# A change to a kernel

A Trainium2 kernel in Tile for eight cores. Each change is traced through the code before it is run; then its result is given, and at the end why.

## The inputs

From the reference program:

~~~python
kernel_name = 'mk_prb_d1_jaxref_r4_a7467f'
~~~

The reference program's inputs, by name, type and shape, before any split over the cores:

~~~text
L0_attn_x: bfloat16 [4, 1024, 512]
L0_attn_qkv_w: bfloat16 [1536, 512]
L0_attn_qkv_norm_w: bfloat16 [512]
L0_attn_proj_w: bfloat16 [512, 512]
L0_attn_proj_norm_w: bfloat16 [512]
L0_attn_norm_w: bfloat16 [512]
L0_attn_s: bfloat16 [16]
L0_ffn_w_gate: bfloat16 [2048, 512]
L0_ffn_w_up: bfloat16 [2048, 512]
L0_ffn_w_down: bfloat16 [512, 2048]
~~~

## The kernel

This version passes the check below.

~~~python
from concourse import mybir
import concourse.bass as bass
from concourse.libnrt import PhysicalAddress
from concourse.replica_groups import (
    get_dma_mask_from_physical,
    logical_to_physical_core_id,
)
BF = mybir.dt.bfloat16
F32 = mybir.dt.float32
ACT = mybir.ActivationFunctionType
ALU = mybir.AluOpType
AX = mybir.AxisListType
G8 = [list(range(8))]
ALL = ("core_a", "core_b", "hbm")
EPS = 1.1920928955078125e-07
def input_shard_spec():
    return {
        "L0_attn_x": (("core_a", "core_b"), "hbm", None),
        "L0_attn_qkv_w": (("core_a", "core_b"), "hbm"),
        "L0_attn_proj_w": (ALL, None),
        "L0_attn_qkv_norm_w": ("hbm",),
        "L0_ffn_w_gate": (ALL, None),
        "L0_ffn_w_up": (ALL, None),
        "L0_ffn_w_down": (None, ALL),
    }
def kernel(tc, ins, outs):
    with (
        tc.sbuf_pool(name="sb", bufs=1) as sb,
        tc.sbuf_pool(name="wk", bufs=3) as wk,
        tc.psum_pool(name="ps", bufs=1) as ps,
        tc.manual_schedule(),
    ):
        _body(tc, ins, outs, sb, wk, ps)
def _body(tc, ins, outs, sb, wk, ps):
    nc = tc.nc
    x = ins["L0_attn_x"]
    out = outs[0]
    wg, wu, wd = ins["L0_ffn_w_gate"], ins["L0_ffn_w_up"], ins["L0_ffn_w_down"]
    wq, wp = ins["L0_attn_qkv_w"], ins["L0_attn_proj_w"]
    s_in = ins["L0_attn_s"]
    PE, V, S, P = nc.tensor, nc.vector, nc.scalar, nc.gpsimd
    def T(shape, dt, name, tag=None):
        return sb.tile(shape, dt, name=name, tag=tag or name)
    def MM(dt=F32, n=512):
        return ps.tile([128, n], dt, name="mm", tag="mm", bufs=4)
    def SC(dt=F32):
        return ps.tile([128, 512], dt, name="sc", tag="sc", bufs=4)
    g_nat = [T([128, 512], BF, f"g_nat{j}", f"qT{j}") for j in range(2)]
    u_nat = T([128, 512], BF, "u_nat", "qT2")
    u_blk = T([128, 4, 2, 64], BF, "u_blk", "qT3")
    a_all = T([128, 1024], BF, "a_all", "y10")
    p_blk = T([128, 2, 4, 32], BF, "p_blk")
    d_blk = T([128, 16, 64], BF, "d_blk", "y11")
    wg2, wu2 = (w.rearrange("(p j) c -> j p c", j=2) for w in (wg, wu))
    x_sb = [T([128, 512], BF, f"x_sb{t}") for t in range(4)]
    def load_x(eng, t):
        eng.dma_start(out=x_sb[t][:], in_=x[0, t * 128:(t + 1) * 128, :])
    load_x(nc.sync, 0)
    nc.scalar.dma_start(out=g_nat[0][:], in_=wg2[0])
    load_x(nc.sync, 1)
    load_x(nc.scalar, 2)
    load_x(nc.sync, 3)
    nc.sync.dma_start(out=u_nat[:], in_=wu2[0])
    nc.sync.dma_start(out=g_nat[1][:], in_=wg2[1])
    s_bc = T([128, 16], BF, "s_bc")
    s_pg = T([128, 4], BF, "s_pg")
    qnw = T([128, 2], BF, "qnw")
    nwp = T([128, 2, 4], BF, "nwp")
    def late_loads():
        qs = wq.rearrange("(m j) (b f) -> b j m f", j=32, b=4)
        for b in range(4):
            nc.sync.dma_start(out=a_all[32 * b:32 * b + 32, 0:768].rearrange("p (m f) -> p m f", m=12), in_=qs[b])
        nc.sync.dma_start(out=a_all[:, 768:], in_=wp[:, :].flatten().rearrange("(p f) -> p f", p=128))
        nc.sync.dma_start(out=qnw[:], in_=ins["L0_attn_qkv_norm_w"][:].rearrange("(p k) -> p k", p=128))
        nc.sync.dma_start(out=s_bc[:], in_=s_in[:].unsqueeze(0).broadcast_to([128, 16]))
        for i in range(4):
            src = s_in[:].rearrange("(g i) -> i g", i=4)[i:i + 1, :].broadcast_to([32, 4])
            nc.sync.dma_start(out=s_pg[32 * i:32 * i + 32, :], in_=src)
        for w, name in enumerate(("L0_attn_norm_w", "L0_attn_proj_norm_w")):
            nw = ins[name][:].rearrange("(g i e) -> g e i", g=4, i=4)
            for g in range(4):
                nc.sync.dma_start(out=nwp[32 * g:32 * g + 32, w], in_=nw[g])
        us = wu2[1].rearrange("(a j) (h b f) -> b h j a f", a=4, h=2, b=4)
        ds = wd.rearrange("(m j) (b f) -> b j m f", j=32, b=4)
        for b in range(4):
            for h in range(2):
                nc.sync.dma_start(out=u_blk[32 * b:32 * b + 32, :, h], in_=us[b, h])
        ps = wp.rearrange("(m j) (b f) -> b j m f", j=32, b=4)
        for b in range(4):
            for m in range(2):
                nc.sync.dma_start(out=p_blk[32 * b:32 * b + 32, m].rearrange("p k i -> p (k i)"), in_=ps[b][:, m])
        for b in range(4):
            nc.sync.dma_start(out=d_blk[32 * b:32 * b + 32], in_=ds[b])
    GW = [T([128, 8, 512], BF, f"GW{j}") for j in range(2)]
    UW = [T([128, 8, 512], BF, f"UW{j}") for j in range(2)]
    AW = T([128, 8, 2, 384], BF, "AW")
    PW = T([128, 8, 4, 64], BF, "PW")
    DW = T([128, 8, 2, 512], BF, "DW")
    ST = T([128, 8, 2], F32, "ST")
    FG = T([128, 9, 128], BF, "FG")
    O = [T([128, 8, 512], BF, f"O{t}") for t in range(4)]
    ident = T([128, 128], BF, "ident")
    ones = T([128, 128], BF, "ones")
    V.memset(ones[:], 1.0)
    P.affine_select(ident[:], ones[:], [[-1, 128]], ALU.is_equal, 0.0, base=0, channel_multiplier=1)
    warm = T([128, 512], BF, "warm")
    V.memset(warm[:], 0.0)
    wact = T([128, 1], F32, "wact")
    S.activation(wact[:], ones[:, 0:1], ACT.Sqrt)
    epsv = T([128, 1], F32, "epsv")
    V.memset(epsv[:], 1e-5)
    nhalf = T([128, 4], F32, "nhalf")
    V.memset(nhalf[:], -0.5)
    V.memset(FG[:, 0], 0.0)
    Sl = T([128, 4, 4, 32], F32, "Sl")
    Sin = T([128, 4, 32], F32, "Sin")
    pid = V.partition_id()
    slot = V.snap((pid & 1) * pid)
    coll = tc.collective(
        replica_groups=G8,
        shared_outs=[b[:] for b in (*GW, *UW, AW, PW, DW, ST, FG)],
        sems=9,
    )
    cc = coll.__enter__()
    sem = cc.sems
    def gather(dst, src, k):
        inc = cc.remote_dma_broadcast_einops(dst, src, remote_sem=sem[k], repeat="R p f -> S p R f")
        return k, inc, dst
    def arrived(h):
        k, inc, dst = h
        cc.wait_inc(sem[k], inc, acquire=[dst])
    def both(h1, h2, *dst):
        assert h1[0] == h2[0]
        cc.wait_inc(sem[h1[0]], h1[1] + h2[1], acquire=list(dst))
    def trans(blocks, pt):
        for i, b in enumerate(blocks):
            PE.transpose(pt[:, i * 128:(i + 1) * 128], b, ident[:])
        return pt
    def ktiles(t):
        v = t[:].rearrange("p (h i k) -> p h k i", h=2, k=2)
        return [v[:, k // 2, k % 2] for k in range(4)]
    gT = [T([128, 512], BF, f"gT{j}") for j in range(2)]
    uT = [T([128, 512], BF, f"uT{j}", f"uT{j}") for j in range(2)]
    dT = T([128, 2, 512], BF, "dT")
    xT = T([128, 4, 512], BF, "xT")
    mv = T([128, 4, 2], F32, "mv")
    std = T([128, 4], F32, "std")
    rstd = T([128, 4], F32, "rstd")
    xn = [T([128, 512], BF, f"xn{t}", f"v2{t}") for t in range(4)]
    def warmup(n):
        p = MM()
        for _ in range(n):
            PE.matmul(p[:, 0:256], warm[:, 0:128], warm[:, 0:256], start=True, stop=True)
    def bn(t):
        bs = wk.tile([128, 6], F32, name="bs", tag="bs", bufs=4)
        V.bn_stats(bs[:], x_sb[t][:])
        return bs
    def stdv(lo, hi):
        S.activation(std[:, lo:hi], mv[:, lo:hi, 1], ACT.Sqrt, bias=epsv[:, 0:1])
    def recip(lo, hi):
        V.reciprocal(rstd[:, lo:hi], std[:, lo:hi])
    def xnorm(t):
        V.tensor_scalar(xn[t][:], x_sb[t][:], mv[:, t, 0:1], rstd[:, t:t + 1], ALU.subtract, ALU.mult)
    def xevac(eng, t, pt):
        eng(xT[:, :, t * 128:(t + 1) * 128], pt[:].rearrange("p (k c) -> p k c", k=4))
    warmup(8)
    b0 = bn(0)
    V.bn_aggr(mv[:, 0], b0[:])
    pga = trans(ktiles(g_nat[0])[0:2], SC(BF))
    S.copy(gT[0][:, 0:256], pga[:, 0:256])
    stdv(0, 1)
    pgb = trans(ktiles(g_nat[0])[2:4], SC(BF))
    S.copy(gT[0][:, 256:512], pgb[:, 0:256])
    S.copy(a_all[0:1, 0:1], ones[0:1, 0:1])
    late_loads()
    warmup(5)
    hG0a = gather(GW[0][:, :, 0:256], gT[0][:, 0:256], 0)
    hG0b = gather(GW[0][:, :, 256:512], gT[0][:, 256:512], 1)
    b1 = bn(1)
    recip(0, 1)
    V.bn_aggr(mv[:, 1], b1[:])
    stdv(1, 2)
    sq = T([128, 512], BF, "sq", "vN3")
    ssq = T([128, 1], F32, "ssq")
    S.activation(sq[:], x_sb[3][:], ACT.Copy, scale=1.0 / 512, accum_out=mv[:, 3, 0:1])
    S.activation(sq[:], x_sb[3][:], ACT.Square, scale=-1.0, bias=mv[:, 3, 0:1], accum_out=ssq[:])
    xnorm(0)
    px0 = trans(ktiles(xn[0]), SC(BF))
    recip(1, 2)
    xnorm(1)
    xevac(V.tensor_copy, 0, px0)
    xevac(S.copy, 1, trans(ktiles(xn[1]), SC(BF)))
    pu0 = trans(ktiles(u_nat), SC(BF))
    pg1 = trans(ktiles(g_nat[1]), SC(BF))
    b2 = bn(2)
    V.tensor_scalar(mv[:, 3, 1:2], ssq[:], 1.0 / 512, None, ALU.mult)
    V.bn_aggr(mv[:, 2], b2[:])
    stdv(2, 4)
    V.tensor_copy(uT[0][:], pu0[:])
    S.copy(gT[1][:], pg1[:])
    S.activation(wact[:], ones[:, 0:1], ACT.Silu)
    recip(2, 4)
    xnorm(2)
    xnorm(3)
    sil = [[None] * 8 for j in range(2)]
    gu = [[T([128, 512], BF, f"gu{j}_{r}") for r in range(8)] for j in range(2)]
    def gate_mm(j, r, p, lo, hi, ks=range(4), first=True):
        for k in ks:
            PE.matmul(p[:, lo:hi], GW[j][:, r, k * 128:(k + 1) * 128], xT[:, k, lo:hi], start=first and k == 0, stop=k == 3)
    def gate_silu(j, r, p):
        sil[j][r] = wk.tile([128, 512], BF, name="sil", tag="sil", bufs=9)
        S.activation(sil[j][r][:], p[:], ACT.Silu)
    def gate(j, r):
        p = MM()
        gate_mm(j, r, p, 0, 512)
        gate_silu(j, r, p)
    def up_mm(j, r, p):
        for k in range(4):
            PE.matmul(p[:], UW[j][:, r, k * 128:(k + 1) * 128], xT[:, k], start=k == 0, stop=k == 3)
    def up(j, r, p=None):
        if p is None:
            p = SC() if j and r < 4 else MM()
            up_mm(j, r, p)
        V.tensor_tensor(gu[j][r][:], p[:], sil[j][r][:], ALU.mult)
    arrived(hG0a)
    arrived(hG0b)
    pgs = [MM() for _ in range(4)] + [SC() for _ in range(2)]
    for r in range(6):
        gate_mm(0, r, pgs[r], 0, 128, (0, 1))
    for r in range(6):
        gate_mm(0, r, pgs[r], 128, 256, (0, 1), False)
    gate_mm(0, 0, pgs[0], 0, 256, (2, 3))
    xevac(V.tensor_copy, 2, trans(ktiles(xn[2]), SC(BF)))
    gate_mm(0, 1, pgs[1], 0, 256, (2, 3))
    xevac(V.tensor_copy, 3, trans(ktiles(xn[3]), SC(BF)))
    gate_mm(0, 2, pgs[2], 0, 256, (2, 3))
    gate_mm(0, 3, pgs[3], 0, 256, (2, 3))
    gate_mm(0, 4, pgs[4], 0, 256, (2, 3))
    gate_mm(0, 5, pgs[5], 0, 256, (2, 3))
    asum = T([128, 2], F32, "asum")
    V.tensor_reduce(asum[:, 0:1], a_all[:, 0:768], AX.X, ALU.add, apply_absolute_value=True)
    V.tensor_reduce(asum[:, 1:2], a_all[:, 768:], AX.X, ALU.add, apply_absolute_value=True)
    hST = gather(ST[:], asum[:], 3)
    hU0 = gather(UW[0][:], uT[0][:], 2)
    hG1 = gather(GW[1][:], gT[1][:], 4)
    for r in range(6):
        gate_mm(0, r, pgs[r], 256, 512)
        gate_silu(0, r, pgs[r])
    rt = T([128, 4], F32, "rt")
    r2 = T([128, 4], F32, "r2")
    tmp4 = T([128, 4], F32, "tmp4")
    V.tensor_tensor(tmp4[:], rstd[:], rstd[:], ALU.mult)
    V.tensor_tensor(tmp4[:], tmp4[:], mv[:, :, 1], ALU.mult)
    V.tensor_scalar(tmp4[:], tmp4[:], EPS, None, ALU.add)
    P.tensor_tensor(rt[:], tmp4[:], nhalf[:], ALU.pow)
    P.tensor_tensor(r2[:], rt[:], rt[:], ALU.mult)
    diff = T([128, 128], F32, "diff")
    P.iota(diff[:], [[1, 128]], base=0, channel_multiplier=-1, allow_small_or_imprecise_dtypes=True)
    tau = T([128, 128], F32, "tau")
    P.iota(tau[:], [[1, 128]], base=0, channel_multiplier=0, allow_small_or_imprecise_dtypes=True)
    rev = T([128, 1], F32, "rev")
    P.iota(rev[:], [[0, 1]], base=128, channel_multiplier=-1, allow_small_or_imprecise_dtypes=True)
    sneg_bc = T([128, 16], F32, "sneg_bc")
    V.tensor_scalar(sneg_bc[:], s_bc[:], -1.0, None, ALU.mult)
    V.tensor_scalar(diff[:], diff[:], 0.0, None, ALU.max)
    md = [T([128, 2, 4, 128], F32, f"md{i}", ("o2", "oS")[i]) for i in range(2)]
    for g in range(4):
        P.tensor_tensor(md[g // 2][:, g % 2], diff[:].unsqueeze(1).broadcast_to([128, 4, 128]),
                        sneg_bc[:, 4 * g:4 * g + 4].unsqueeze(2).broadcast_to([128, 4, 128]), ALU.mult)
    P.memset(Sl[:, 0], 0.0)
    arrived(hST)
    st_sum = T([128, 2], F32, "st_sum")
    st_hi = T([128, 2], BF, "st_hi")
    st_lo = T([128, 2], BF, "st_lo")
    V.tensor_reduce(st_sum[:], ST[:].rearrange("p r c -> p c r"), AX.X, ALU.add)
    V.tensor_copy(st_hi[:], st_sum[:])
    V.tensor_tensor(st_lo[:], st_sum[:], st_hi[:], ALU.subtract)
    gate(0, 6)
    psb = SC()
    PE.matmul(psb[:, 0:2], ones[:], st_hi[:], start=True, stop=False)
    PE.matmul(psb[:, 0:2], ones[:], st_lo[:], start=False, stop=True)
    mw = T([128, 2], F32, "mw")
    V.tensor_scalar(mw[:, 0:1], psb[:, 0:1], 1.0 / (1536 * 512), 1e-5, ALU.mult, ALU.max)
    V.tensor_scalar(mw[:, 1:2], psb[:, 1:2], 1.0 / (512 * 512), 1e-5, ALU.mult, ALU.max)
    thr = T([128, 2, 2], F32, "thr")
    V.tensor_scalar(thr[:, 0], mw[:], 0.5, None, ALU.mult)
    V.tensor_scalar(thr[:, 1], mw[:], -0.5, None, ALU.mult)
    qn = T([128, 1024], BF, "qn", "y12")
    lt = T([128, 1024], BF, "lt", "y13")
    def ternary(src, lo, hi, c):
        V.tensor_scalar(lt[:, lo:hi], src, thr[:, 1, c:c + 1], None, ALU.is_lt)
        V.tensor_scalar(qn[:, lo:hi], src, thr[:, 0, c:c + 1], None, ALU.is_gt)
        V.tensor_tensor(qn[:, lo:hi], qn[:, lo:hi], lt[:, lo:hi], ALU.subtract)
    qnw_f = T([128, 2], F32, "qnw_f")
    V.tensor_copy(qnw_f[:], qnw[:])
    ternary(a_all[:, 0:768], 0, 768, 0)
    gate(0, 7)
    arrived(hU0)
    p00 = MM()
    up_mm(0, 0, p00)
    aT = T([128, 2, 384], BF, "aT")
    aB = T([128, 2, 384], BF, "aB", "wkv")
    V.transpose(aB[:].rearrange("p t (m j) -> p t m j", j=32), qn[:, 0:768].rearrange("p (m i t) -> p t m i", i=32, t=2))
    for k in range(2):
        V.tensor_scalar(aT[:, k], aB[:, k], qnw_f[:, k:k + 1], None, ALU.mult)
    hA = gather(AW[:].rearrange("p r k c -> p r (k c)"), aT[:].rearrange("p k c -> p (k c)"), 5)
    sneg_pg = T([128, 4], F32, "sneg_pg")
    V.tensor_scalar(sneg_pg[:], s_pg[:], -1.0, None, ALU.mult)
    lamr = T([128, 16], BF, "lamr")
    S.activation(lamr[:], sneg_bc[:], ACT.Exp, scale=rev[:, 0:1])
    lamT = T([128, 4], F32, "lamT")
    S.activation(lamT[:], sneg_pg[:], ACT.Exp, scale=128.0)
    lamTb = lamT[:].unsqueeze(2).broadcast_to([128, 4, 32])
    lamp = T([128, 4, 4], F32, "lamp")
    for c in range(4):
        S.activation(lamp[:, c], sneg_pg[:], ACT.Exp, scale=128.0 * c)
    lam = T([128, 4, 128], BF, "lam")
    for g in range(4):
        S.activation(lam[:, g], tau[:], ACT.Exp, scale=sneg_pg[:, g:g + 1])
    mask = T([128, 16, 128], BF, "mask")
    def causal(g):
        P.affine_select(mask[:, 4 * g:4 * g + 4], mask[:, 4 * g:4 * g + 4], [[0, 4], [1, 128]], ALU.is_ge, 0.0, base=0, channel_multiplier=-1)
    for g in range(4):
        S.activation(mask[:, 4 * g:4 * g + 4], md[g // 2][:, g % 2], ACT.Exp)
        causal(g)
    for r in range(8):
        up(0, r, None if r else p00)
    S.activation(wact[:], ones[:, 0:1], ACT.Silu)
    nw_f = T([128, 4], F32, "nw_f")
    V.tensor_copy(nw_f[:], nwp[:, 0])
    npw = T([128, 4], F32, "npw")
    V.tensor_tensor(npw[:], nwp[:, 0], nwp[:, 1], ALU.mult)
    qT = [T([128, 512], BF, f"qT{g}") for g in range(4)]
    q2T = [T([128, 512], BF, f"q2T{g}") for g in range(4)]
    kT = [T([128, 512], BF, f"kT{g}") for g in range(4)]
    vN = [T([128, 512], BF, f"vN{c}") for c in range(4)]
    v2 = [T([128, 512], BF, f"v2{c}") for c in range(4)]
    def qk(j):
        p = MM()
        for k in range(4):
            PE.matmul(p[:], AW[:, (j // 3) * 2 + k // 2, k % 2, (j % 3) * 128:(j % 3) * 128 + 128], xT[:, k], start=k == 0, stop=k == 3)
        return p
    arrived(hA)
    uT4 = uT[1][:].rearrange("p (h t a j) -> p h a t j", h=2, t=2, a=4)
    for h in range(2):
        V.transpose(uT4[:, h], u_blk[:, :, h].rearrange("p a (i t) -> p a t i", t=2))
    kB = T([128, 4, 4, 128], BF, "kB", "o2")
    kN = T([128, 4, 4, 4, 32], BF, "kN", "oS")
    kD = nc.dram_tensor("k_blocks", [128, 4, 4, 128], BF)
    for g in range(4):
        p = qk(4 + g)
        S.copy(kT[g][:], p[:])
        V.transpose(kB[:, g].rearrange("p b (c d) -> p b c d", c=4), kT[g][:].rearrange("p (c b t) -> p b c t", c=4, b=4))
        nc.sync.dma_start(out=kD[:, :, g], in_=kB[:, g])
    for b in range(4):
        nc.sync.dma_start(out=kN[32 * b:32 * b + 32], in_=kD[:, b].rearrange("(h t) g c -> t h (g c)", h=4))
    ternary(p_blk[:].rearrange("p m k i -> p (m k i)"), 768, 1024, 1)
    pT = T([128, 256], BF, "pT")
    V.transpose(pT[:].rearrange("p (k m j) -> p m k j", k=4, m=2), qn[:, 768:].rearrange("p (m k i) -> p m k i", m=2, k=4))
    V.transpose(dT[:].rearrange("p t (m j) -> p t m j", m=16), d_blk[:].rearrange("p m (i t) -> p t m i", t=2))
    for c in range(4):
        p = MM()
        for lo, hi, r0, m0 in ((0, 128, 4, 256), (128, 512, 6, 0)):
            for k in range(4):
                PE.matmul(p[:, lo:hi], xT[:, k, c * 128:(c + 1) * 128], AW[:, r0 + k // 2, k % 2, m0:m0 + hi - lo], start=k == 0, stop=k == 3)
        S.mul(vN[c][:], p[:], r2[:, c:c + 1])
        P.tensor_tensor(
            v2[c][:].rearrange("p (h e) -> p h e", h=16),
            vN[c][:].rearrange("p (h e) -> p h e", h=16),
            lamr[:].unsqueeze(2).broadcast_to([128, 16, 32]), ALU.mult)
    def q_group(g):
        p = qk(g)
        S.copy(qT[g][:], p[:])
        P.tensor_tensor(
            q2T[g][:].rearrange("p (c t) -> p c t", c=4), qT[g][:].rearrange("p (c t) -> p c t", c=4),
            lam[:, g].unsqueeze(1).broadcast_to([128, 4, 128]), ALU.mult)
    q_group(0)
    q_group(1)
    q_group(2)
    q_group(3)
    arrived(hG1)
    oS = T([128, 4, 512], BF, "oS")
    o2 = T([128, 4, 512], BF, "o2")
    w2 = [T([128, 512], BF, f"w2{i}", f"kT{i}") for i in range(4)]
    def score_mm(g):
        sc4 = [SC() for _ in range(4)]
        for c in range(4):
            for i in range(4):
                PE.matmul(
                    sc4[i][:, c * 128:(c + 1) * 128],
                    kT[g][32 * i:32 * i + 32, c * 128:(c + 1) * 128],
                    qT[g][32 * i:32 * i + 32, c * 128:(c + 1) * 128],
                    start=True, stop=True, tile_position=(32 * i, 0))
        return sc4
    def score_mask(g, i, sc):
        if g < 3:
            Pm = T([128, 512], BF, f"P{g}_{i}")
        else:
            Pm = T([128, 512], BF, f"P{g}_{i}", f"y1{i}")
        eng = V
        halves = 1
        if g == 3 and i in (0, 3) or g < 3 and i == 0:
            halves = 2 if (g, i) == (3, 0) else 1
            raw = T([128, 512], BF, f"raw{g}_{i}", f"gT{(g + (i > 0)) % 2}")
            n = 512 // halves
            for q in range(halves):
                S.copy(raw[:, q * n:q * n + n], sc[:, q * n:q * n + n])
            eng, sc = V if i else P, raw
        n = 4 // halves
        for q in range(halves):
            cols = slice(q * n * 128, (q + 1) * n * 128)
            eng.tensor_tensor(
                Pm[:, cols].rearrange("p (c t) -> p c t", c=n), sc[:, cols].rearrange("p (c t) -> p c t", c=n),
                mask[:, 4 * g + i].unsqueeze(1).broadcast_to([128, n, 128]), ALU.mult)
        return Pm
    def scores(g):
        sc4 = score_mm(g)
        return [score_mask(g, i, sc4[i]) for i in range(4)]
    def cross():
        po = [MM() for _ in range(4)]
        for c in range(4):
            cols = slice(c * 128, (c + 1) * 128)
            for g in range(4):
                for i in range(4):
                    PE.matmul(po[i][32 * g:32 * g + 32, cols], St[32 * i:32 * i + 32, c, g], q2T[g][32 * i:32 * i + 32, cols],
                              start=c == 0, stop=False, tile_position=(32 * i, 32 * g))
        return po
    def intra(i, p):
        for c in range(4):
            cols = slice(c * 128, (c + 1) * 128)
            for g in range(4):
                h = 4 * g + i
                PE.matmul(p[32 * g:32 * g + 32, cols], vN[c][:, 32 * h:32 * h + 32], Ps[g][i][:, cols],
                          start=False, stop=c == 3, tile_position=(0, 32 * g))
        S.activation(o2[:, i], p[:], ACT.Square)
        S.activation(w2[i][:], p[:], ACT.Square, scale=nw_f[:, i:i + 1])
        S.mul(oS[:, i], p[:], npw[:, i:i + 1])
    pkv = MM()
    for c in range(4):
        for g in range(4):
            for i in range(4):
                h = 4 * g + i
                PE.matmul(
                    pkv[32 * i:32 * i + 32, c * 128 + 32 * g:c * 128 + 32 * g + 32],
                    kN[:, i, g, c], v2[c][:, 32 * h:32 * h + 32],
                    start=True, stop=True, tile_position=(0, 32 * i))
    wkv = T([128, 4, 4, 32], F32, "wkv")
    pkv4 = pkv[:].rearrange("p (c g e) -> p c g e", c=4, g=4)
    V.tensor_tensor(wkv[:], pkv4, lamp[:, ::-1].unsqueeze(3).broadcast_to([128, 4, 4, 32]), ALU.mult)
    Fb = T([128, 128], BF, "Fb")
    with nc.allow_low_precision(reason="sum of four terms, rounded once to the bf16 payload"):
        V.tensor_reduce(Fb[:], wkv[:].rearrange("p c g e -> p (g e) c"), AX.X, ALU.add)
    hF = gather(FG[:, 1:9], Fb[:], 6)
    hU1 = gather(UW[1][:], uT[1][:], 8)
    hD = gather(DW[:].rearrange("p r k c -> p r (k c)"), dT[:].rearrange("p k c -> p (k c)"), 7)
    hP = gather(PW[:].rearrange("p r k c -> p r (k c)"), pT[:], 7)
    S.copy(Sl[:, 1:4], pkv4[:, 0:3])
    stmp = T([128, 4, 32], F32, "stmp")
    for c in range(2, 4):
        P.tensor_tensor(stmp[:], Sl[:, c - 1], lamTb, ALU.mult)
        P.tensor_tensor(Sl[:, c], Sl[:, c], stmp[:], ALU.add)
    Ps = [scores(0)]
    gate(1, 0)
    gate(1, 1)
    gate(1, 2)
    arrived(hF)
    Sd = T([128, 4, 4, 32], F32, "Sd", "wkv")
    fin = FG[:, bass.ds(slot, 1)].rearrange("p o (g e) -> p (o g) e", g=4)
    V.tensor_copy(Sin[:], fin)
    P.tensor_tensor(Sd[:], Sin[:].unsqueeze(1).broadcast_to([128, 4, 4, 32]), lamp[:].unsqueeze(3).broadcast_to([128, 4, 4, 32]), ALU.mult)
    St = T([128, 4, 4, 32], BF, "St")
    P.tensor_tensor(St[:], Sd[:], Sl[:], ALU.add)
    Ps.append(scores(1))
    gate(1, 3)
    gate(1, 4)
    Ps.append(scores(2))
    gate(1, 5)
    gate(1, 6)
    Ps.append(scores(3))
    gate(1, 7)
    arrived(hU1)
    up(1, 0)
    po = cross()
    for i in range(4):
        intra(i, po[i])
    for r in range(1, 8):
        up(1, r)
        if r in (3, 4, 5):
            V.tensor_tensor(o2[:, 0], o2[:, 0], o2[:, r - 2], ALU.add)
            P.tensor_tensor(w2[0][:], w2[0][:], w2[r - 2][:], ALU.add)
    both(hD, hP, DW[:], PW[:])
    coll.__exit__(None, None, None)
    coll = tc.collective(replica_groups=G8, shared_outs=[o[:] for o in O], sems=9)
    cc = coll.__enter__()
    sem = cc.sems
    m3 = T([128, 1], F32, "m3")
    V.tensor_tensor(m3[:], mw[:, 0:1], mw[:, 0:1], ALU.mult)
    V.tensor_tensor(m3[:], m3[:], mw[:, 0:1], ALU.mult)
    gt = T([128, 4], F32, "gt")
    V.tensor_scalar(gt[:], rt[:], m3[:, 0:1], 32.0 ** -0.5, ALU.mult, ALU.mult)
    g2 = T([128, 4], F32, "g2")
    V.tensor_tensor(g2[:], gt[:], gt[:], ALU.mult)
    pss = SC()
    for t in range(4):
        cols = slice(t * 128, (t + 1) * 128)
        PE.matmul(pss[:, 2 * t:2 * t + 1], o2[:, 0, cols], ones[:, 0:1], start=True, stop=True)
        PE.matmul(pss[:, 2 * t + 1:2 * t + 2], w2[0][:, cols], ones[:, 0:1], start=True, stop=True)
    ms = T([128, 4, 2], F32, "ms")
    V.tensor_scalar(ms[:].rearrange("p t c -> p (t c)"), pss[:, 0:8], 1.0 / 512, None, ALU.mult)
    t1 = T([128, 4], F32, "t1")
    V.tensor_tensor(t1[:], g2[:], ms[:, :, 0], ALU.mult)
    i1 = T([128, 4], F32, "i1")
    V.tensor_scalar(t1[:], t1[:], 1e-6, None, ALU.add)
    P.tensor_tensor(i1[:], t1[:], nhalf[:], ALU.pow)
    A1 = T([128, 4], F32, "A1")
    V.tensor_tensor(A1[:], gt[:], i1[:], ALU.mult)
    t2 = T([128, 4], F32, "t2")
    V.tensor_tensor(t2[:], A1[:], A1[:], ALU.mult)
    V.tensor_tensor(t2[:], t2[:], ms[:, :, 1], ALU.mult)
    i2 = T([128, 4], F32, "i2")
    V.tensor_scalar(t2[:], t2[:], EPS, None, ALU.add)
    P.tensor_tensor(i2[:], t2[:], nhalf[:], ALU.pow)
    B1 = T([128, 4], F32, "B1")
    V.tensor_tensor(B1[:], A1[:], i2[:], ALU.mult)
    V.tensor_scalar(B1[:], B1[:], mw[:, 1:2], None, ALU.mult)
    y1 = [T([128, 512], F32, f"y1{t}") for t in range(4)]
    def proj(t):
        p = SC()
        for k in range(4):
            PE.matmul(p[:].rearrange("p (q c) -> p q c", q=8), oS[:, k, t * 128:(t + 1) * 128],
                      PW[:, :, k], start=k == 0, stop=k == 3)
        V.scalar_tensor_tensor(y1[t][:], p[:], B1[:, t:t + 1], x_sb[t][:], ALU.mult, ALU.add)
    proj(0)
    proj(1)
    proj(2)
    proj(3)
    out_v = out.rearrange("b (h n p) d -> n p (b h) d", p=128, n=4)
    ot = [O[t][:, 0] for t in range(4)]
    every = [(0, 8)]
    split = [(0, 4), (4, 8)]
    pieces = [(t, lo, lo + 256, 1 + t, every) for t in range(2) for lo in (0, 256)]
    pieces += [(2, 0, 256, 3, every), (2, 256, 512, 4, every), (3, 0, 256, 5, split), (3, 256, 512, 7, split)]
    loc = sem[0]
    for b in (uT[1], dT, pT):
        P.memset(b[0:1, 0:1] if b is not dT else b[0:1, 0, 0:1], 0.0)
    cc.wait_entry_barrier(synchronizes=[o[:] for o in O])
    def down(t, lo, hi, k, groups):
        p = MM()
        c = 0
        for step in ((128, 64, 64) if (t, hi) == (3, 512) else (hi - lo,)):
            cols = slice(lo + c, lo + c + step)
            n = 0
            for j in range(2):
                for r in range(8):
                    PE.matmul(p[:, 0:step], gu[j][r][:, t * 128:(t + 1) * 128], DW[:, r, j, cols], start=n == 0, stop=n == 15)
                    n += 1
            V.tensor_tensor(ot[t][:, cols], p[:, 0:step], y1[t][:, cols], ALU.add)
            c += step
            if c < hi - lo:
                p = MM()
        for arm in tc.SwitchCoreId([mybir.EngineType.Pool, mybir.EngineType.SP], n=128):
            r = arm.logical % 8
            base = arm.logical - r
            tgt = logical_to_physical_core_id(base)
            pa = PhysicalAddress.from_phys(tgt)
            masks = [get_dma_mask_from_physical(logical_to_physical_core_id(base + q), tgt) for q in range(8)]
            if r:
                q = [a <= r < b for a, b in groups].index(True)
                cc.remote_dma(O[t][:, r, lo:hi], ot[t][:, lo:hi], remote_sem=sem[k + q], pid=pa.pnc, routing_id=pa.rid,
                              dma_engine_mask=masks[r], local_sem=loc)
                if t == 3 and hi == 512:
                    cc.wait_inc(loc, masks[r].bit_count() * len(pieces), acquire_for_writing=[o for o in ot], block_collective=True)
            else:
                last = (t, hi) == (3, 512)
                if last:
                    nc.sync.dma_start(out=out_v[t, :, 0:1, lo:hi], in_=O[t][:, 0:1, lo:hi])
                whole = t < 2
                for q, (a, b) in enumerate(groups if hi == 512 or not whole else ()):
                    total = sum(m.bit_count() for m in masks[max(a, 1):b])
                    first = 0 if whole else lo
                    cc.wait_inc(sem[k + q], total * (1 + whole), acquire=[O[t][:, max(a, 1):b, first:hi]])
                    a = max(a, int(last))
                    parts = ((a, 4), (4, b)) if t == 1 else ((a, b),)
                    for a, b in parts:
                        nc.sync.dma_start(out=out_v[t, :, a:b, first:hi], in_=O[t][:, a:b, first:hi])
    for piece in pieces:
        down(*piece)
    coll.__exit__(None, None, None)
~~~

## The check

Each version is built for the chip and then run in the instruction-level simulator with its race detector on. The run must end, and the outputs must be finite and agree with the reference within bounds. A version can fail by a data race, a semaphore race, a deadlock, NaN or inf, wrong values, a read of memory that it has not written, or a refusal by the build. The simulator fills memory that was never written with NaN and refuses most reads of bytes that still belong to an earlier tile. Tile gives a tile its slot at its first write; tiles of one tag take their slots in the order in which the code first writes them, while other ready work may be reordered; a deadlock over slots is found when the kernel is built. The race detector takes semaphore waits and drains, with what follows from them, as order. Queue order serves between TensorE's matmuls and transposes, except in the row-tile case below; on another engine it does not order a compute instruction's write after an earlier compute instruction's read, whatever the distance. It also counts as data races, when nothing orders them, two engines on one PSUM bank and 32-partition quadrant, reads included; two matmuls from different row tiles of one tiling mode into one bank and quadrant; and two Pool instructions in which different Q7 cores both read or both write the same 16 partitions, the cores being counted from each operand's start partition. A wait on an engine's compute instruction covers its earlier compute instructions. Most reads of SBUF or PSUM bytes last written under another tensor's name are refused, padding included.

## Change 1, to the kernel above

~~~diff
--- before.py
+++ after.py
@@ -53,8 +53,14 @@
     d_blk = T([128, 16, 64], BF, "d_blk", "y11")
     wg2, wu2 = (w.rearrange("(p j) c -> j p c", j=2) for w in (wg, wu))
     x_sb = [T([128, 512], BF, f"x_sb{t}") for t in range(4)]
+    turned = (1, 2)
     def load_x(eng, t):
-        eng.dma_start(out=x_sb[t][:], in_=x[0, t * 128:(t + 1) * 128, :])
+        if t in turned:
+            for j in range(2):
+                lo = t * 128 + 64 * (1 - j)
+                eng.dma_start(out=x_sb[t][64 * j:64 * j + 64, :], in_=x[0, lo:lo + 64, :])
+        else:
+            eng.dma_start(out=x_sb[t][:], in_=x[0, t * 128:(t + 1) * 128, :])
     load_x(nc.sync, 0)
     nc.scalar.dma_start(out=g_nat[0][:], in_=wg2[0])
     load_x(nc.sync, 1)
@@ -87,8 +93,7 @@
                 nc.sync.dma_start(out=u_blk[32 * b:32 * b + 32, :, h], in_=us[b, h])
         ps = wp.rearrange("(m j) (b f) -> b j m f", j=32, b=4)
         for b in range(4):
-            for m in range(2):
-                nc.sync.dma_start(out=p_blk[32 * b:32 * b + 32, m].rearrange("p k i -> p (k i)"), in_=ps[b][:, m])
+            nc.sync.dma_start(out=p_blk[32 * b:32 * b + 32].rearrange("p m k i -> p m (k i)"), in_=ps[b])
         for b in range(4):
             nc.sync.dma_start(out=d_blk[32 * b:32 * b + 32], in_=ds[b])
     GW = [T([128, 8, 512], BF, f"GW{j}") for j in range(2)]
@@ -262,7 +267,11 @@
     P.iota(rev[:], [[0, 1]], base=128, channel_multiplier=-1, allow_small_or_imprecise_dtypes=True)
     sneg_bc = T([128, 16], F32, "sneg_bc")
     V.tensor_scalar(sneg_bc[:], s_bc[:], -1.0, None, ALU.mult)
+    V.tensor_scalar(diff[64:128, 0:64], diff[64:128, 0:64], 128.0, None, ALU.add)
     V.tensor_scalar(diff[:], diff[:], 0.0, None, ALU.max)
+    rev_t = T([128, 1], F32, "rev_t")
+    V.tensor_scalar(rev_t[0:64], rev[0:64], -64.0, None, ALU.add)
+    V.tensor_scalar(rev_t[64:128], rev[64:128], 64.0, None, ALU.add)
     md = [T([128, 2, 4, 128], F32, f"md{i}", ("o2", "oS")[i]) for i in range(2)]
     for g in range(4):
         P.tensor_tensor(md[g // 2][:, g % 2], diff[:].unsqueeze(1).broadcast_to([128, 4, 128]),
@@ -308,6 +317,8 @@
     V.tensor_scalar(sneg_pg[:], s_pg[:], -1.0, None, ALU.mult)
     lamr = T([128, 16], BF, "lamr")
     S.activation(lamr[:], sneg_bc[:], ACT.Exp, scale=rev[:, 0:1])
+    lamr_t = T([128, 16], BF, "lamr_t")
+    S.activation(lamr_t[:], sneg_bc[:], ACT.Exp, scale=rev_t[:, 0:1])
     lamT = T([128, 4], F32, "lamT")
     S.activation(lamT[:], sneg_pg[:], ACT.Exp, scale=128.0)
     lamTb = lamT[:].unsqueeze(2).broadcast_to([128, 4, 32])
@@ -319,10 +330,15 @@
         S.activation(lam[:, g], tau[:], ACT.Exp, scale=sneg_pg[:, g:g + 1])
     mask = T([128, 16, 128], BF, "mask")
     def causal(g):
-        P.affine_select(mask[:, 4 * g:4 * g + 4], mask[:, 4 * g:4 * g + 4], [[0, 4], [1, 128]], ALU.is_ge, 0.0, base=0, channel_multiplier=-1)
+        for j in range(2):
+            m = mask[64 * j:64 * j + 64, 4 * g:4 * g + 4, 64 * j:64 * j + 64]
+            P.affine_select(m, m, [[0, 4], [1, 64]], ALU.is_ge, 0.0, base=0, channel_multiplier=-1)
     for g in range(4):
         S.activation(mask[:, 4 * g:4 * g + 4], md[g // 2][:, g % 2], ACT.Exp)
         causal(g)
+    lam_t = T([128, 4, 128], BF, "lam_t")
+    for j in range(2):
+        P.tensor_copy(lam_t[:, :, 64 * j:64 * j + 64], lam[:, :, 64 - 64 * j:128 - 64 * j])
     for r in range(8):
         up(0, r, None if r else p00)
     S.activation(wact[:], ones[:, 0:1], ACT.Silu)
@@ -367,13 +383,13 @@
         P.tensor_tensor(
             v2[c][:].rearrange("p (h e) -> p h e", h=16),
             vN[c][:].rearrange("p (h e) -> p h e", h=16),
-            lamr[:].unsqueeze(2).broadcast_to([128, 16, 32]), ALU.mult)
+            (lamr_t if c in turned else lamr)[:].unsqueeze(2).broadcast_to([128, 16, 32]), ALU.mult)
     def q_group(g):
         p = qk(g)
         S.copy(qT[g][:], p[:])
-        P.tensor_tensor(
-            q2T[g][:].rearrange("p (c t) -> p c t", c=4), qT[g][:].rearrange("p (c t) -> p c t", c=4),
-            lam[:, g].unsqueeze(1).broadcast_to([128, 4, 128]), ALU.mult)
+        q4, q24 = (a[g][:].rearrange("p (c t) -> p c t", c=4) for a in (qT, q2T))
+        for cs, l in ((slice(0, 4, 3), lam), (slice(1, 3), lam_t)):
+            P.tensor_tensor(q24[:, cs], q4[:, cs], l[:, g].unsqueeze(1).broadcast_to([128, 2, 128]), ALU.mult)
     q_group(0)
     q_group(1)
     q_group(2)
@@ -382,15 +398,20 @@
     oS = T([128, 4, 512], BF, "oS")
     o2 = T([128, 4, 512], BF, "o2")
     w2 = [T([128, 512], BF, f"w2{i}", f"kT{i}") for i in range(4)]
+    def seen(c, j):
+        if (c in turned) == (j == 1):
+            return 0, 128
+        return (64, 128) if j else (0, 64)
     def score_mm(g):
         sc4 = [SC() for _ in range(4)]
-        for c in range(4):
-            for i in range(4):
-                PE.matmul(
-                    sc4[i][:, c * 128:(c + 1) * 128],
-                    kT[g][32 * i:32 * i + 32, c * 128:(c + 1) * 128],
-                    qT[g][32 * i:32 * i + 32, c * 128:(c + 1) * 128],
-                    start=True, stop=True, tile_position=(32 * i, 0))
+        for c in (0, 1, 3, 2):
+            for j in ((1, 0) if c in turned else (0, 1)):
+                lo, hi = seen(c, j)
+                for i in range(4):
+                    rows = slice(32 * i, 32 * i + 32)
+                    PE.matmul(sc4[i][64 * j:64 * j + 64, c * 128 + lo:c * 128 + hi],
+                              kT[g][rows, c * 128 + 64 * j:c * 128 + 64 * j + 64], qT[g][rows, c * 128 + lo:c * 128 + hi],
+                              start=True, stop=True, tile_position=(32 * i, 64 * j))
         return sc4
     def score_mask(g, i, sc):
         if g < 3:
@@ -425,13 +446,18 @@
                     PE.matmul(po[i][32 * g:32 * g + 32, cols], St[32 * i:32 * i + 32, c, g], q2T[g][32 * i:32 * i + 32, cols],
                               start=c == 0, stop=False, tile_position=(32 * i, 32 * g))
         return po
-    def intra(i, p):
-        for c in range(4):
-            cols = slice(c * 128, (c + 1) * 128)
-            for g in range(4):
-                h = 4 * g + i
-                PE.matmul(p[32 * g:32 * g + 32, cols], vN[c][:, 32 * h:32 * h + 32], Ps[g][i][:, cols],
-                          start=False, stop=c == 3, tile_position=(0, 32 * g))
+    def intra(pair, po):
+        for ab in (pair, pair[::-1]):
+            for n, c in enumerate((0, 1, 3, 2)):
+                for j in ((1, 0) if c in turned else (0, 1)):
+                    i = ab[j]
+                    lo, hi = seen(c, j)
+                    for g in range(4):
+                        h = 4 * g + i
+                        PE.matmul(po[i][32 * g:32 * g + 32, c * 128 + lo:c * 128 + hi],
+                                  vN[c][64 * j:64 * j + 64, 32 * h:32 * h + 32], Ps[g][i][64 * j:64 * j + 64, c * 128 + lo:c * 128 + hi],
+                                  start=False, stop=n == 3 and ab is not pair, tile_position=(64 * j, 32 * g))
+    def squares(i, p):
         S.activation(o2[:, i], p[:], ACT.Square)
         S.activation(w2[i][:], p[:], ACT.Square, scale=nw_f[:, i:i + 1])
         S.mul(oS[:, i], p[:], npw[:, i:i + 1])
@@ -481,8 +507,10 @@
     arrived(hU1)
     up(1, 0)
     po = cross()
-    for i in range(4):
-        intra(i, po[i])
+    for pair in ((0, 1), (2, 3)):
+        intra(pair, po)
+        for i in pair:
+            squares(i, po[i])
     for r in range(1, 8):
         up(1, r)
         if r in (3, 4, 5):
@@ -580,9 +608,10 @@
                     first = 0 if whole else lo
                     cc.wait_inc(sem[k + q], total * (1 + whole), acquire=[O[t][:, max(a, 1):b, first:hi]])
                     a = max(a, int(last))
-                    parts = ((a, 4), (4, b)) if t == 1 else ((a, b),)
-                    for a, b in parts:
-                        nc.sync.dma_start(out=out_v[t, :, a:b, first:hi], in_=O[t][:, a:b, first:hi])
+                    rows = ((0, 64), (64, 0)) if t in turned else ((0, 0),)
+                    n = 128 // len(rows)
+                    for o, i in rows:
+                        nc.sync.dma_start(out=out_v[t, o:o + n, a:b, first:hi], in_=O[t][i:i + n, a:b, first:hi])
     for piece in pieces:
         down(*piece)
     coll.__exit__(None, None, None)
~~~

### Trace

1. The hunks in order.
 - `load_x`: x_sb[1] and x_sb[2] load as swapped 64-row halves.
 - `late_loads`: p_blk takes one DMA per b.
 - diff[64:128, 0:64] gains 128; new tile rev_t.
 - New tile lamr_t.
 - `causal`: two 64x64 diagonal blocks on Pool; new tile lam_t.
 - v2 uses lamr_t for c in 1, 2; q2T is made in two column sets.
 - `seen` and `score_mm`: sc4 banks (tag "sc") written by half blocks.
 - `intra` and `squares`: po banks (tag "mm"), row tiles 0 and 64.
 - Output DMAs of tiles 1 and 2 in halves; the split of t == 1 goes.

2. Loads. For t=1, j=0 gives lo=192: partitions 0..63 hold tokens 64..127 of that tile. j=1 gives lo=128: partitions 64..127 hold tokens 0..63. All 128 rows are written before bn reads them. The wp shard is 64x512, so `ps[b]` is [32, 2, 128], matching `p_blk[...]` as p m (k i). Dim 0 alone steps partitions. Closed.

3. Does the output undo the turn? `out_v[t, 0:64]` comes from O rows 64:128 and `out_v[t, 64:128]` from rows 0:64. The `wait_inc` ahead acquires all rows of O[t][:, max(a,1):b]. The a=0 part is ot, core 0's own sum, as before. For t=1, a=0 and b=8 in one range replaces the parts (0,4) and (4,8). Each row is named once.

4. Decays. rev is 128-p. At p=10 of a turned tile the token is 74, wanted 54, and rev_t gives 118-64=54. At p=70 the token is 6, wanted 122, and 58+64=122. For lam_t, j=0 copies lam columns 64..127 to 0..63 and j=1 copies 0..63 to 64..127, so all columns are written. For q2T, `slice(0, 4, 3)` is c=0 and 3 and `slice(1, 3)` is c=1 and 2, each two blocks, matching the [128, 2, 128] broadcast. St depends on whole 128-token chunks, with v2 weighted by token, so the order within a chunk does not matter.

5. Mask values. With key partition 70 (token 6) and query column 10 (token 74), the distance wanted is 68, and diff is 10-70+128=68. The diagonal 64x64 blocks have t-p under both layouts, and `causal` clips them with base 0 because both starts move by 64. Block [0:64, 64:128] keeps t-p for plain tiles. Block [64:128, 0:64] is no longer zeroed for plain tiles; it must then go unused. The Pool slices start at 0 and 64, write disjoint partitions, and their later readers depend on those writes. Space grows by lam_t 1024 bytes plus two small tiles; a rough sum of the pools stays about 4 KiB below the usable 208 KiB. In KiB: gathered buffers 16x3+12+4+2.3+32=98.3; gu and sil 25; P tiles 12; y1 8; q, q2, k, v, v2 20; x_sb and xT 8; o2 and oS 8; mask, lam, lam_t 6; gT, uT, dT 6; the rest (Sl, wkv, aT, warm, St, p_blk, Sin, stmp, diff, tau, ident, ones, pT, Fb) about 11; small tiles under 2. That is near 204, so space closes.

6. `score_mm`, g=0. Plain c=0: j=0 gives seen=(0,128), so partitions 0..63 and columns 0..127 are written. j=1 gives (64,128), so partitions 64..127 and columns 64..127. Turned c=1: j=1 gives (0,128), partitions 64..127 and columns 128..255. j=0 gives (0,64), partitions 0..63 and columns 128..191. c=3 repeats the plain form: partitions 64..127 get columns 448..511. c=2 repeats the turned form. Each sc4[i] takes only row tile 32*i, and `64 * j` matches its output start. Row tiles are clean here.

7. Who writes the four remaining blocks of sc4[i]? They are partitions 64..127 x columns 0..63 and 384..447, and partitions 0..63 x columns 192..255 and 320..383. The loop names none of them. A `start=True` matmul clears written-bits over its bank and quadrants, but by the Trainium skill's PSUM page it leaves unwritten bytes with their old data. So no value under the new tile's name arrives there.

8. Does anything read them? The hunk leaves `score_mask` alone. For (0,0), halves=1: `S.copy(raw[:, q * n:q * n + n], sc[:, q * n:q * n + n])` reads all 128 partitions and columns 0..511. For i=1..3, `eng.tensor_tensor(...)` with `sc[:, cols]` and n=4 reads the whole bank. For (3,0), two halves of 256 columns also cover everything. Every call therefore reads all four unwritten blocks.

9. What lies there? SC() tiles share four slots. Earlier holders include `pgs[4]` and `pgs[5]`, with 512 fp32 columns, and psb. The slots used in scores(0) hold bytes of transposes, gate sums or psb. These are bytes last written under another tile's name, or never written. The products go into Pm blocks that `intra` skips through `seen`, so the values would not reach the output, but the read itself is of the refused kind. It occurs on the first `scores(0)`, whatever the schedule.

10. `intra`, pair (0,1). Pass one, ab=(0,1): row tile 0 writes po[0] and row tile 64 writes po[1]. Pass two, ab=(1,0): row tile 0 writes po[1] and row tile 64 writes po[0]. Boundary: pass one ends with c=2, j=1 into po[1] and then j=0 into po[0], four matmuls each. Pass two begins with c=0, j=0 into po[1] from row tile 0. Both are 64-row tiles, in the same bank and quadrants 32g. Does anything order them? No wait or other engine stands between, and queue order does not serve across row tiles. The Trainium skill's PSUM page says different row tiles may not access one bank at the same time and leaves synchronisation to software. A row-tile conflict is therefore exposed here too, later in the run.

11. Accumulation in `intra`: `cross` starts each bank at c=0 and writes all columns, so later adds land on set bits. `squares` reads each po[i] after both passes. The sums are correct apart from the ordering of step 10.

12. Weighing. The token turn, decays, mask and output mapping are consistent. Two faults remain. The full-bank reads of sc4 tiles with four unwritten 64x64 blocks are certain and come first, at `scores(0)`. The unordered row tiles in `intra` come later. The forecast is a refused read of stale PSUM bytes, with a data race as the second candidate.

Verdict before the run: it reads memory that it has not written, or goes out of bounds (chance of passing: 4 in 100).

### Result

The version read memory that it had not written, or went out of bounds.

~~~text
concourse.bass_interp.WorkerFailure: Worker process crashed during simulation: 1 (exit code 1), 2 (exit code 1), 3 (exit code 1), 4 (exit code 1), 5 (exit code 1), 6 (exit code 1), 7 (exit code 1), 8 (exit code 1)
Worker 1 raised RuntimeError: Attempt to read data for psum tensor sc_787 (id: 41) accessed memory that's potentially conflicting with
- sc_343 (line 47, id: 16)
(The other workers' errors are in this exception's `raised`, and on stderr.)
~~~

## Trying a fix

Step 8 found it, resting on 7: the copy or masking of score bank sc_787 (id 41) reads blocks still named sc_343 (id 16, `SC()`, line 47). Step 10's row tiles are mended too, and `causal`, where Pool cores 0-3 take partitions 64..127, elsewhere served by cores 4-7.

~~~diff
--- before.py
+++ after.py
@@ -332,6 +332,6 @@
     def causal(g):
         for j in range(2):
-            m = mask[64 * j:64 * j + 64, 4 * g:4 * g + 4, 64 * j:64 * j + 64]
-            P.affine_select(m, m, [[0, 4], [1, 64]], ALU.is_ge, 0.0, base=0, channel_multiplier=-1)
+            m = mask[0:64 * j + 64, 4 * g:4 * g + 4, 64 * j:64 * j + 64]
+            P.affine_select(m, m, [[0, 4], [1, 64]], ALU.is_ge, 0.0, base=64 * j, channel_multiplier=-1)
     for g in range(4):
         S.activation(mask[:, 4 * g:4 * g + 4], md[g // 2][:, g % 2], ACT.Exp)
@@ -419,19 +419,18 @@
         else:
             Pm = T([128, 512], BF, f"P{g}_{i}", f"y1{i}")
-        eng = V
-        halves = 1
+        eng, raw = V, None
         if g == 3 and i in (0, 3) or g < 3 and i == 0:
-            halves = 2 if (g, i) == (3, 0) else 1
             raw = T([128, 512], BF, f"raw{g}_{i}", f"gT{(g + (i > 0)) % 2}")
-            n = 512 // halves
-            for q in range(halves):
-                S.copy(raw[:, q * n:q * n + n], sc[:, q * n:q * n + n])
-            eng, sc = V if i else P, raw
-        n = 4 // halves
-        for q in range(halves):
-            cols = slice(q * n * 128, (q + 1) * n * 128)
-            eng.tensor_tensor(
-                Pm[:, cols].rearrange("p (c t) -> p c t", c=n), sc[:, cols].rearrange("p (c t) -> p c t", c=n),
-                mask[:, 4 * g + i].unsqueeze(1).broadcast_to([128, n, 128]), ALU.mult)
+            eng = V if i else P
+        for c in range(4):
+            for j in range(2):
+                lo, hi = seen(c, j)
+                rows = slice(64 * j, 64 * j + 64)
+                cols = slice(c * 128 + lo, c * 128 + hi)
+                src = sc
+                if raw is not None:
+                    S.copy(raw[rows, cols], sc[rows, cols])
+                    src = raw
+                (V if j else eng).tensor_tensor(Pm[rows, cols], src[rows, cols], mask[rows, 4 * g + i, lo:hi], ALU.mult)
         return Pm
     def scores(g):
@@ -449,4 +448,9 @@
     def intra(pair, po):
         for ab in (pair, pair[::-1]):
+            if ab is not pair:
+                gap = SC()
+                PE.matmul(gap[:, 0:1], warm[:, 0:128], warm[:, 0:1], start=True, stop=True)
+                S.copy(wact[:], gap[:, 0:1])
+                PE.matmul(gap[:, 0:1], warm[:, 0:128], warm[:, 0:1], start=True, stop=True)
             for n, c in enumerate((0, 1, 3, 2)):
                 for j in ((1, 0) if c in turned else (0, 1)):
~~~

The eight `seen` rectangles per bank are exactly those `score_mm` writes and `intra` reads. Between passes, `wact` is copied from `gap` and the second `gap` matmul must wait for that copy, which follows pass one. `causal` starts at partition 0 with base 64 for the right half; Pool masks no upper rows. No SBUF tile is added. The remaining risks are how the detector treats this handshake, the extra `sc` slot turn, and the closeness of values never yet compared. Chance of passing: 77 in 100.

The patched version passed the check.

The patched version passed, though it was not run on a chip. Reads now match writes, so the refused read is cured and the half blocks stay. The `gap` handshakes and new `causal` slices were not tested alone. PE gives up overlap between the two passes of each pair, and Pool its share of multiplies on partitions 64..127. "Pool masks no upper rows" holds for `score_mask` only: `causal` with `base=64 * j` still covers all 128 at j=1.

## Why change 1 failed

The rule comes from the check: most reads of bytes last written under another tensor's name are refused. Before the change, each `score_mm` matmul filled a whole 128x128 block, so full-bank reads were safe. For this fault alone only the checker objects: the stale products land in `Pm` blocks that `intra` skips, and by the Trainium skill's PSUM page unwritten bytes keep old data. A chip run of it was not made.

The trace in hindsight. The forecast was right, by the right cause. Steps 6 to 8 decided it. Step 5 is incomplete. The `causal(3)` slice that starts at partition 64 is followed on Pool by the copy into `lam_t`, which starts at partition 0. Cores being counted from each operand's start, different cores write partitions 64..127 in the two.

Step 9 left open whether the bytes were last written under another tile's name or never written. For the read that was reported, the message names an earlier tile, `sc_343`. It does not settle step 10: row tiles 0 and 64 both write `po[0]` and `po[1]` across the two passes with nothing ordering them, which by the PSUM page could harm a chip. The patched version removes this candidate along with the refused read. Its pass shows that the whole is accepted, not that this candidate would have been reported.

To carry over. When a matmul loop over a PSUM tile is narrowed to skip masked blocks, list the blocks it no longer writes and check that no read of that tile takes them, unless something else writes them first. If the skipping also splits the contraction into row tiles, check which row tiles meet in one bank. Where a Pool operand no longer starts at partition 0, check which cores serve its partitions in the neighbouring Pool instructions.
